# Second feed-forward matmul: finer hand-off of the high fp16 part and reordered high/low products on the tensor engine

A Trainium2 kernel in raw Bass, reviewed for correctness before it was run.

## The reference

~~~python
import numpy as np
import jax
import jax.numpy as jnp
def _softmax(x, axis=-1):
    return jax.nn.softmax(x, axis=axis)
def _gelu(x):
    return jax.nn.gelu(x, approximate=True)
def _silu(x):
    return jax.nn.silu(x)
def _sigmoid(x):
    return jax.nn.sigmoid(x)
def _layernorm(x, axis=-1, eps=1e-05):
    m = jnp.mean(x, axis=axis, keepdims=True)
    v = jnp.var(x, axis=axis, keepdims=True)
    return (x - m) / jnp.sqrt(v + eps)
def _scatter_add(tgt, idx, src, axis=0):
    return tgt.at[idx].add(src)
def _segment_sum(src, seg, n):
    return jax.ops.segment_sum(src, seg, n)
kernel_name = 'mk_xattn_ffn_d1_seqx_r4_3e3110'
def setup_inputs(seed: int=0):
    np.random.seed(seed)
    _w = jnp.asarray
    def _rec_inputs():
        import jax
        import jax.numpy as jnp
        _rk = jax.random.key(seed)
        x = 7.22e-05 + 1 * jax.random.normal(jax.random.fold_in(_rk, 1), (1, 2048, 256), jnp.float32)
        _lenS = 2048 - jax.random.randint(jax.random.fold_in(_rk, 7), (1,), 0, max(1, 2048 // 4) + 1, jnp.int32)
        _lenS2 = 1601 - jax.random.randint(jax.random.fold_in(_rk, 8), (1,), 0, max(1, 1601 // 4) + 1, jnp.int32)
        _ctx_1024P = jax.random.normal(jax.random.fold_in(_rk, 11), (1, 16, 256), jnp.float32)
        _ctx_1024c = jax.random.dirichlet(jax.random.fold_in(_rk, 511), 0.3 * jnp.ones((16,), jnp.float32), (1, 1601))
        _ctx_1024t = jnp.einsum('bsk,bkd->bsd', _ctx_1024c, _ctx_1024P)
        _ctx_1024t = _ctx_1024t * jax.lax.rsqrt(jnp.mean(jnp.square(_ctx_1024t)) + 1e-12) * 0.953939
        ctx_1024 = 4.13588e-05 + 0.999923 * (_ctx_1024t + 0.3 * jax.random.normal(jax.random.fold_in(_rk, 611), (1, 1601, 256), jnp.float32))
        return (x, ctx_1024)
    x, ctx_1024 = _rec_inputs()
    def _L0_xattn_setup():
        import math
        import jax, jax.numpy as jnp
        import numpy as np
        H = 16
        D_MODEL = 256
        DK = D_MODEL // H
        K_FACTOR = 2
        def _time_delay_agg_inference(v, corr):
            B, _, _, L = v.shape
            top_k = min(int(K_FACTOR * math.log(L)), L)
            mean_value = jnp.mean(corr, axis=(1, 2))
            weights, delay = jax.lax.top_k(mean_value, top_k)
            tmp_corr = jax.nn.softmax(weights, axis=-1)
            idx = (delay[:, :, None] + jnp.arange(L)) % L
            gathered = jnp.take_along_axis(v[:, None], idx[:, :, None, None, :], axis=-1)
            return jnp.einsum('bk,bkhdl->bhdl', tmp_corr, gathered)
        key = jax.random.key(seed)
        ks = jax.random.split(key, 11)
        B, L, D = (4, 512, D_MODEL)
        s = 1.0 / math.sqrt(D)
        return {'queries': jax.random.normal(ks[0], (B, L, D), jnp.float32), 'keys': jax.random.normal(ks[1], (B, L, D), jnp.float32), 'values': jax.random.normal(ks[2], (B, L, D), jnp.float32), 'Wq': jax.random.normal(ks[3], (D, H * DK), jnp.float32) * s, 'bq': jnp.zeros((H * DK,), jnp.float32), 'Wk': jax.random.normal(ks[4], (D, H * DK), jnp.float32) * s, 'bk': jnp.zeros((H * DK,), jnp.float32), 'Wv': jax.random.normal(ks[5], (D, H * DK), jnp.float32) * s, 'bv': jnp.zeros((H * DK,), jnp.float32), 'Wo': jax.random.normal(ks[6], (H * DK, D), jnp.float32) * s, 'bo': jnp.zeros((D,), jnp.float32)}
    _L0_xattn_all = _L0_xattn_setup()
    _L0_xattn_in = {k: v for k, v in _L0_xattn_all.items() if k in ('Wq', 'bq', 'Wk', 'bk', 'Wv', 'bv', 'Wo', 'bo')}
    del _L0_xattn_all
    def _L0_ffn_setup():
        import jax, jax.numpy as jnp
        import numpy as np
        def _ste(w, w_q):
            return w + jax.lax.stop_gradient(w_q - w)
        def quantize_w8_per(w, axis):
            amax = jnp.clip(jnp.max(jnp.abs(w), axis=axis, keepdims=True), 1e-08, None)
            scale = 127.0 / amax
            w_q = jnp.clip(jnp.round(w * scale), -128.0, 127.0) / scale
            return _ste(w, w_q)
        def quantize_a16(x):
            amax = jnp.clip(jnp.max(jnp.abs(x)), 1e-08, None)
            scale = 32767.0 / amax
            x_q = jnp.clip(jnp.round(x * scale), -32768.0, 32767.0) / scale
            return _ste(x, x_q)
        key = jax.random.key(seed)
        k1, k2, k3 = jax.random.split(key, 3)
        d_model, d_ff = (256, 1024)
        x = jax.random.normal(k1, (4, 512, d_model), dtype=jnp.float32)
        W_in = jax.random.normal(k2, (d_model, d_ff), dtype=jnp.float32) / np.sqrt(d_model)
        b_in = jnp.zeros((d_ff,), dtype=jnp.float32)
        W_out = jax.random.normal(k3, (d_ff, d_model), dtype=jnp.float32) / np.sqrt(d_ff)
        b_out = jnp.zeros((d_model,), dtype=jnp.float32)
        return {'x': x, 'W_in': W_in, 'b_in': b_in, 'W_out': W_out, 'b_out': b_out}
    _L0_ffn_all = _L0_ffn_setup()
    _L0_ffn_in = {k: v for k, v in _L0_ffn_all.items() if k in ('W_in', 'b_in', 'W_out', 'b_out')}
    del _L0_ffn_all
    return {'x': x, 'ctx_1024': ctx_1024, 'L0_xattn_Wq': _L0_xattn_in['Wq'], 'L0_xattn_bq': _L0_xattn_in['bq'], 'L0_xattn_Wk': _L0_xattn_in['Wk'], 'L0_xattn_bk': _L0_xattn_in['bk'], 'L0_xattn_Wv': _L0_xattn_in['Wv'], 'L0_xattn_bv': _L0_xattn_in['bv'], 'L0_xattn_Wo': _L0_xattn_in['Wo'], 'L0_xattn_bo': _L0_xattn_in['bo'], 'L0_ffn_W_in': _L0_ffn_in['W_in'], 'L0_ffn_b_in': _L0_ffn_in['b_in'], 'L0_ffn_W_out': _L0_ffn_in['W_out'], 'L0_ffn_b_out': _L0_ffn_in['b_out']}
def reference(x, ctx_1024, L0_xattn_Wq, L0_xattn_bq, L0_xattn_Wk, L0_xattn_bk, L0_xattn_Wv, L0_xattn_bv, L0_xattn_Wo, L0_xattn_bo, L0_ffn_W_in, L0_ffn_b_in, L0_ffn_W_out, L0_ffn_b_out):
    import jax
    import jax.numpy as jnp
    def _L0_xattn_ref(queries, keys, values, Wq, bq, Wk, bk, Wv, bv, Wo, bo):
        import math
        import jax, jax.numpy as jnp
        import numpy as np
        H = 16
        D_MODEL = 256
        DK = D_MODEL // H
        K_FACTOR = 2
        def _time_delay_agg_inference(v, corr):
            B, _, _, L = v.shape
            top_k = min(int(K_FACTOR * math.log(L)), L)
            mean_value = jnp.mean(corr, axis=(1, 2))
            weights, delay = jax.lax.top_k(mean_value, top_k)
            tmp_corr = jax.nn.softmax(weights, axis=-1)
            idx = (delay[:, :, None] + jnp.arange(L)) % L
            gathered = jnp.take_along_axis(v[:, None], idx[:, :, None, None, :], axis=-1)
            return jnp.einsum('bk,bkhdl->bhdl', tmp_corr, gathered)
        B, Lq, _ = queries.shape
        Lk = keys.shape[1]
        q = (queries @ Wq + bq).reshape(B, Lq, H, DK)
        k = (keys @ Wk + bk).reshape(B, Lk, H, DK)
        v = (values @ Wv + bv).reshape(B, Lk, H, DK)
        if Lq > Lk:
            pad = ((0, 0), (0, Lq - Lk), (0, 0), (0, 0))
            k = jnp.pad(k, pad)
            v = jnp.pad(v, pad)
        else:
            k = k[:, :Lq]
            v = v[:, :Lq]
        qt = jnp.transpose(q, (0, 2, 3, 1))
        kt = jnp.transpose(k, (0, 2, 3, 1))
        vt = jnp.transpose(v, (0, 2, 3, 1))
        qf = jnp.fft.rfft(qt)
        kf = jnp.fft.rfft(kt)
        c = qf.real * kf.real + 1j * -(qf.imag * kf.imag)
        corr = jnp.fft.irfft(c, n=Lq).astype(qt.dtype)
        agg = _time_delay_agg_inference(vt, corr)
        out = jnp.transpose(agg, (0, 3, 1, 2)).reshape(B, Lq, H * DK)
        return out @ Wo + bo
    def _L0_ffn_ref(x, W_in, b_in, W_out, b_out):
        import jax, jax.numpy as jnp
        import numpy as np
        def _ste(w, w_q):
            return w + jax.lax.stop_gradient(w_q - w)
        def quantize_w8_per(w, axis):
            amax = jnp.clip(jnp.max(jnp.abs(w), axis=axis, keepdims=True), 1e-08, None)
            scale = 127.0 / amax
            w_q = jnp.clip(jnp.round(w * scale), -128.0, 127.0) / scale
            return _ste(w, w_q)
        def quantize_a16(x):
            amax = jnp.clip(jnp.max(jnp.abs(x)), 1e-08, None)
            scale = 32767.0 / amax
            x_q = jnp.clip(jnp.round(x * scale), -32768.0, 32767.0) / scale
            return _ste(x, x_q)
        W_in_sim = quantize_w8_per(W_in, axis=0)
        W_out_sim = quantize_w8_per(W_out, axis=1)
        x_sim = quantize_a16(x)
        hidden = jax.nn.gelu(x_sim @ W_in_sim + b_in, approximate=False)
        hidden_sim = quantize_a16(hidden)
        out = hidden_sim @ W_out_sim + b_out
        return out
    x = x + _L0_xattn_ref(_layernorm(x, axis=-1), ctx_1024, ctx_1024, L0_xattn_Wq, L0_xattn_bq, L0_xattn_Wk, L0_xattn_bk, L0_xattn_Wv, L0_xattn_bv, L0_xattn_Wo, L0_xattn_bo)
    x = x + _L0_ffn_ref(_layernorm(x, axis=-1), L0_ffn_W_in, L0_ffn_b_in, L0_ffn_W_out, L0_ffn_b_out)
    return x
_drawn_inputs = setup_inputs
def setup_inputs(seed=0):
    import zlib
    import numpy as np
    out = dict(_drawn_inputs(seed))
    spreads = {'L0_xattn_bq': (0.0, 0.1),
     'L0_xattn_bk': (0.0, 0.1),
     'L0_xattn_bv': (0.0, 0.1),
     'L0_xattn_bo': (0.0, 0.1),
     'L0_ffn_b_in': (0.0, 0.1),
     'L0_ffn_b_out': (0.0, 0.1)}
    factors = {}
    for name, (base, spread) in spreads.items():
        noise = np.random.default_rng([zlib.crc32(name.encode()), seed]).standard_normal(out[name].shape)
        drawn = base * np.exp(spread * noise) if base else spread * noise
        out[name] = jnp.asarray(drawn.astype(out[name].dtype))
    for name, factor in factors.items():
        out[name] = (out[name] * factor).astype(out[name].dtype)
    return out
~~~

## The kernel before

This version passed the check below.

Parts that the change does not touch are left out, as marked.

~~~python
import concourse.bass as bass
from concourse import mybir
from contextlib import ExitStack
import numpy as np
T = 2048
TC = 1601
D = 256
FF = 1024
NA, NB = 128, 16
NS, NG, NJ = 64, 16, 4
NM = 32
TOPK = int(2 * np.log(T))
AF = TC // NB
def shape_tables():
    a, b = np.arange(NA), np.arange(NB)
    F = np.zeros((NA, NS, 2))
    for s in range(NS):
        F[:, s, 0] = np.cos(2 * np.pi * ((s * a) % NA) / NA)
        F[:, s, 1] = -np.sin(2 * np.pi * ((s * a) % NA) / NA)
    F[:, 0, 1] = 1.0 - 2.0 * (a % 2)
    U = np.zeros((NS, NM, NB, 2))
    V = np.zeros((NS, NM, NB, 2))
    sign = np.ones((NS, NM))
    for s in range(NS):
        for m in range(NM):
            k, part = m // 2, m % 2
            if s:
                f, w = s + NA * k, 2
            elif k == 0:
                f, w, part, src = (T // 2) * part, 1, 0, 0
            elif k < 8:
                f, w, src = NA * k, 2, 0
            else:
                f, w, src = NA // 2 + NA * (k - 8), 2, 1
            th = 2 * np.pi * ((f * b) % T) / T
            c, n = np.cos(th), -np.sin(th)
            if s:
                U[s, m, :, 0], U[s, m, :, 1] = (c, -n) if part == 0 else (n, c)
            else:
                U[s, m, :, src] = c if part == 0 else n
            V[s, m] = U[s, m] * w / T
            if part:
                sign[s, m] = 1.0 if f > T // 2 else -1.0
    P = V * (sign / D)[:, :, None, None]
    UR, UI, W = np.zeros_like(U), np.zeros_like(U), np.zeros_like(V)
    for m in range(NM):
        UR[:, m], UI[:, m] = U[:, m - m % 2], U[:, m - m % 2 + 1]
        W[:, m] = -V[:, m + 1] if m % 2 == 0 else V[:, m - 1]
    UR[0, 1], UI[0, 0:2], W[0, 0:2] = U[0, 1], 0, 0
    rows = [AF + 1 if x < TC - AF * NB else AF for x in range(NB)]
    ind = np.stack([F[0:rows[x]].sum(0) for x in range(NB)], 1)
    def by_row(x):
        return x.reshape(NG, NJ, NM, 32).transpose(1, 2, 0, 3).reshape(128, -1)
    out = {
        "F": F.reshape(NA, 128),
# ... lines 56 to 62 left out
        "G": np.concatenate([np.tile(np.eye(NG), (NJ, 1)), np.zeros((64, NG))], 0),
# ... lines 64 to 71 left out
    for k, x in out.items():
        at[k] = (pos, pos + x.shape[1])
        pos += x.shape[1]
    return np.concatenate(list(out.values()), 1).astype(np.float32), at
def build(nc, x, ctx_in, wqT, wkT, wvT, wo, winT, wout, cols, rows, tab, out, at):
    f32, bf16, f16 = mybir.dt.float32, mybir.dt.bfloat16, mybir.dt.float16
    ALU, ACT, AX = mybir.AluOpType, mybir.ActivationFunctionType, mybir.AxisListType
    MAGIC = 12582912.0
    TAKEN = -3.3e38
    NCONST = tab.shape[1]
    es = ExitStack()
    with es:
        SL = 4096
        arena = es.enter_context(nc.sbuf_tensor("arena", [128, 9 * SL], f32))
        def slot(n, cols=SL, skip=0):
            return arena[:, n * SL + skip:n * SL + skip + cols]
        xs = slot(0)
        cx = slot(1)
        xh = slot(2)
        xt = slot(3)
        BU = slot(4, 2048).rearrange("p (g c) -> p g c", g=NG)
        NM_ = slot(4, 2048, 2048).rearrange("p (g c) -> p g c", g=NG)
        BUT = slot(3, 2048).rearrange("p (g c) -> p g c", g=NG)
        MIX = slot(3, 2048, 2048).rearrange("p (g c) -> p g c", g=NG)
# ... lines 96 to 99 left out
        H = arena[:, 1 * SL:5 * SL].rearrange("p (f t) -> p f t", f=8)
        Hhi = arena[:, 6 * SL:8 * SL].bitcast(f16).rearrange("p (f t) -> p f t", f=8)
        Hlo5 = slot(5).bitcast(f16).rearrange("p (f t) -> p f t", f=4)
        Hlo8 = slot(8).bitcast(f16).rearrange("p (f t) -> p f t", f=4)
        yhi = slot(5, 2048).bitcast(bf16).rearrange("p (h t) -> p h t", h=2)
        ylo = slot(5, 2048, 2048).bitcast(bf16).rearrange("p (h t) -> p h t", h=2)
        def sb(name, shape, dt=f32):
            return es.enter_context(nc.sbuf_tensor(name, shape, dt))
        tabs = sb("tabs", [128, NCONST])
        def tb(name, p=128):
            return tabs[0:p, at[name][0]:at[name][1]]
        def tb3(name):
            return tb(name).rearrange("p (g c) -> p g c", g=NG)
        wqT_s, wkT_s, wvT_s, wo_s = (slot(6, 512, 512 * i).rearrange("p (h n) -> p h n", h=2) for i in range(4))
        wqk, wvo = sb("wqk", [128, 2, D]), sb("wvo", [128, 2, D])
# ... lines 115 to 126 left out
        wtmp = scr[:, 3, 0:D]
        gram = scr[:, 0, 0:512].rearrange("p (g c) -> p g c", g=NG)
        pr1 = scr[:, 0, 512:1024].rearrange("p (g c) -> p g c", g=NG)
        pr2 = scr[:, 1, 0:512].rearrange("p (g c) -> p g c", g=NG)
        own = scr[0:NS, 1, 512:1024]
        ownq = scr[0:NS, 3, 256:768]
        ins = sb("ins", [NS, NM])
        sm = sb("sm", [128, 704])
        sq = [0]
        def small(n, p=128):
            sq[0] += n
            return sm[0:p, sq[0] - n:sq[0]]
        eps, one, posM, mhalf, ve = *(small(1) for _ in range(4)), small(4)
        bqk, bqbk, qb, qbs = small(2), small(1), small(16), small(16)
        st = small(96).rearrange("p (b k) -> p b k", b=NB)
        mv = small(32).rearrange("p (b k) -> p b k", b=NB)
        sd, rs, nt, nmr = small(16), small(16), small(16), small(16)
        warm = small(2)
        ab, mean, ex, wn, eq, pre, gone = (small(16) for _ in range(7))
        negmx, zr, rz, eqrow, neq = (small(1) for _ in range(5))
        m16 = small(16, NB)
        v16, exv, eqv = small(16), small(16), small(16)
        cand = scr[0:NB, 2, 0:256]
        left = scr[0:NB, 2, 256:256 + 128]
        left2 = scr[:, 2, 512:512 + 256]
        r1, r2 = small(16), small(16)
        wx, wm, wom = small(8), small(8), small(8)
        rf, hrf, wg, rwg = small(8), small(8), small(1), small(1)
        ss1, ss2 = small(8), small(8)
        ym, hm, am, yb, hb = small(4), small(17), small(1), small(1), small(1)
        ysc, hsc, sc1, sc2 = small(1), small(1), small(8), small(1)
        a1, a2, a3 = small(1, 1), small(1, 1), small(1, 1)
        ones = sb("ones", [128, 128])
        inv = sb("inv", [1, 128])
        identb = sb("identb", [128, 128], bf16)
        ps = es.enter_context(nc.psum_tensor("ps", [128, 8, 512], f32))
        def sem(name):
            return es.enter_context(nc.semaphore(name))
        names = ("ld_F ld_wqk ld_tab ld_wv ld_win ld_wout ld_col ld_row "
                 "pe dve_link act_link pool_const bu_ready bo_ready bt_zero x2b_ready nz_ready "
                 "xh_a xh_d qt_ready wqk_ready qc_ready bkb_ready qb_ready ownq_ready qbs_ready wvo_ready bvo_ready bvb_ready gram_a gram_d ab_ready own_ready "
                 "mean_ready cand_ready v16_ready ex_ready eq_ready wn_ready "
                 "w1_ready vh_ready mix_ready bt_ready w2_ready nm_ready os_a os_d x2_d x2_ready sd_ready "
                 "var_ready rs_ready y_a y_d yt_ready am_ready a1_ready ysc_ready winq_ready "
                 "wom_ready wg_ready rf_ready yu_ready yhi_ready yq_ready h_ready hm_ready ha_ready hsc_ready "
                 "yq_scale hu_a hu_d nm_a nm_c hhi_ready hq_ready o_ready out_done ct_ready ones_ready rs2_ready pool_chain xt_a xt_d identb_ready").split()
        S = {n: sem(n) for n in names}
        ld_ctx = [sem(f"ld_ctx{i}") for i in range(5)]
        ld_rest = sem("ld_rest")
        ld_xs = [sem(f"ld_x{i}") for i in range(4)]
        spec_in = [sem(f"spec_in{i}") for i in range(8)]
        spec_sw = [sem(f"spec_sw{i}") for i in range(4)]
        OPENED = 2
        def x2_by(i):
            return (S["x2_d"], i + 1) if i < OPENED else (S["x2_ready"], i - OPENED + 1)
        order = []
        order += [("HT", 0)] + [("CD", i) for i in range(8)] + [("GG", 0), ("SM", 0)]
        order += [("XD", i) for i in range(4)] + [("WVO", 0)] + [("XD", i) for i in range(4, 8)] + [("BVO", 0)] + [("QP", i) for i in range(8)]
        order += [("QB1", 0), ("GR", 0), ("GR", 1), ("QB2", 0), ("GR", 2), ("GR", 3), ("UU", 0), ("WB", 0), ("WB", 1)]
        order += [("VP", 0), ("IN", 0), ("VP", 1), ("ME", 0), ("TM", 0), ("VP", 2), ("BC", 0)]
        order += [("VP", 3), ("EQ", 0), ("VP", 4), ("W1", 0), ("W2", 0), ("VP", 5), ("VP", 6)]
        order += [("MX", 0), ("MX", 1), ("VP", 7), ("OO", 0), ("OO", 1), ("MX", 2), ("MX", 3)]
        order += [("OO", i) for i in range(2, 8)] + [("IV", i) for i in range(8)]
        for i in range(0, 8, 2):
            order += [("TY", i), ("TY", i + 1), ("HT", 1 + i // 2)]
        order += [("AM1", 0), ("AM2", 0), ("HT", 5)]
        order += [("M1", i) for i in range(8)] + [("WG1", 0)] + [("M1", i) for i in range(8, 16)] + [("WG2", 0)]
        order += [("M1", i) for i in range(16, 32)] + [("HT", 6), ("HM1", 0), ("HM2", 0), ("HT", 7)]
        order += [("M2", i) for i in range(8)]
        nth = {u: n for n, u in enumerate(order)}
        emptied = {
            "HT": lambda i: [],
            "CD": lambda i: [(S["ct_ready"], i + 1)],
            "GG": lambda i: [(S["wqk_ready"], 1)],
            "SM": lambda i: [(S["qc_ready"], 1)],
            "QB1": lambda i: [(S["ownq_ready"], 1)],
            "QB2": lambda i: [(S["qbs_ready"], 1)],
            "XD": lambda i: [(S["xt_a" if i % 2 == 0 else "xt_d"], i // 2 + 1)],
            "QP": lambda i: [(S["qt_ready"], i + 1)],
            "GR": lambda i: [(S["gram_a"], i + 1), (S["gram_d"], i + 1)],
            "WVO": lambda i: [(S["wvo_ready"], 1)],
            "BVO": lambda i: [(S["bvo_ready"], 1)],
            "UU": lambda i: [(S["ab_ready"], 1)],
            "VP": lambda i: [(S["vh_ready"], i + 1)],
            "IN": lambda i: [(S["own_ready"], 1)],
            "ME": lambda i: [(S["mean_ready"], 1)],
            "MX": lambda i: [(S["mix_ready"], i + 1)],
            "WG1": lambda i: [(S["wg_ready"], 1)],
            "WG2": lambda i: [(S["rf_ready"], 1)],
            "WB": lambda i: [(S["winq_ready"], i + 1)],
            "TM": lambda i: [(S["cand_ready"], 1)],
# ... lines 218 to 220 left out
            "W2": lambda i: [(S["w2_ready"], 2)],
            "OO": lambda i: [(S["os_a" if i % 2 == 0 else "os_d"], i // 2 + 1)],
            "IV": lambda i: [x2_by(i)],
            "TY": lambda i: [(S["yt_ready"], i + 1)],
# ... lines 225 to 228 left out
            "HM2": lambda i: [(S["hsc_ready"], 1)],
            "M2": lambda i: [(S["o_ready"], i + 1)],
        }
        ACT_SHARE = (2, 3, 3, 2)
        DVE_ROUNDS = (0, 1, 3, 5, 8, 10, 12)
        def piece(h, n):
            return h[:, n % 8, 1024 * (n // 8):1024 * (n // 8) + 1024]
        def rounded_by(n):
            before = sum(k <= n for k in DVE_ROUNDS)
            return (S["hu_d"], before) if n in DVE_ROUNDS else (S["hu_a"], n + 1 - before)
        def bank(stage, i):
            return ps[:, nth[stage, i] % 8, :]
        def filled(eng, stage, i):
            eng.wait_ge(S["pe"], nth[stage, i] + 1)
        def take_bank(pe, stage, i):
            n = nth[stage, i]
            if n >= 8:
                prev, k = order[n - 8]
                for s, v in emptied[prev](k):
                    pe.wait_ge(s, v)
            return bank(stage, i)
        block = es.enter_context(nc.Block())
        @block.sync
        def _(sp):
# ... lines 253 to 277 left out
            for i in range(8):
                sp.wait_ge(S["os_a" if i % 2 == 0 else "os_d"], i // 2 + 1)
                for g in (2 * i, 2 * i + 1) if i % 2 else (2 * i,) if i else ():
                    sp.dma_start(or3[8 * g:8 * g + 8], os3[:, g, :]).then_inc(spec_in[i], 16)
                if i == 1:
# ... lines 283 to 285 left out
            for i in range(8):
                sp.wait_ge(S["o_ready"], i + 1)
                sp.dma_start(o3[:, 512 * i:512 * i + 512], xs[:, 512 * i:512 * i + 512]).then_inc(S["out_done"], 16)
            sp.wait_ge(S["out_done"], 8 * 16)
        def reciprocal_root(e, lo, hi, chain, first):
            r, n_, w = rs[:, lo:hi], nt[:, lo:hi], mv[:, lo:hi, 1]
# ... lines 292 to 294 left out
            chain(e.scalar_tensor_tensor(out=r, in0=n_, scalar=1.5, in1=r, op0=ALU.add, op1=ALU.mult))
            return e.scalar_tensor_tensor(out=nmr[:, lo:hi], in0=mv[:, lo:hi, 0], scalar=-1.0, in1=r,
                                          op0=ALU.mult, op1=ALU.mult)
        @block.gpsimd
        def _(pool):
            g = nc.gpsimd
            chained = [0]
            def chain(ins_):
                chained[0] += 1
                ins_.then_inc(S["pool_chain"], 1)
                pool.wait_ge(S["pool_chain"], chained[0])
            g.memset(ones[:], 1.0).then_inc(S["ones_ready"], 1)
            pool.wait_ge(S["ones_ready"], 1)
            g.memset(one, 1.0)
            g.memset(inv[:], 1.0 / 32767.0)
# ... lines 310 to 315 left out
            pool.wait_ge(S["ld_tab"], 16)
            g.tensor_copy(identb[:], tb("I")).then_inc(S["identb_ready"], 1)
            pool.wait_ge(S["identb_ready"], 1)
            filled(pool, "QP", 7)
            g.memset(BUT, 0.0).then_inc(S["bt_zero"], 1)
# ... lines 321 to 338 left out
            chain(g.tensor_tensor(nmr[:, q], mv[:, q, 0], rs[:, q], ALU.mult))
            g.tensor_scalar(nmr[:, q], nmr[:, q], -1.0, None, ALU.mult).then_inc(S["rs2_ready"], 1)
            pool.wait_ge(S["rs2_ready"], 1)
            x3 = xs.rearrange("p (b d) -> p b d", b=NB)
            pool.wait_ge(S["yq_ready"], 4)
            g.tensor_tensor(x3, x3, rowv[:, D:2 * D].unsqueeze(1).to_broadcast([128, NB, D]), ALU.add).then_inc(S["x2b_ready"], 1)
        def spread(buf, h, bq):
            v = buf[:, h * 2048:(h + 1) * 2048].rearrange("p (s b r) -> p b s r", b=NB, r=2)
            return v[:, 4 * bq:4 * bq + 4]
        @block.scalar
        def _(act):
# ... lines 350 to 357 left out
            for i in range(8):
                filled(act, "CD", i)
                a.copy(spread(ct, i % 2, i // 2), bank("CD", i).rearrange("p (b s r) -> p b s r", b=4, r=2)).then_inc(S["ct_ready"], 1)
            x3 = xs.rearrange("p (b d) -> p b d", b=NB)
            xh3 = xh.rearrange("p (b d) -> p b d", b=NB)
# ... lines 363 to 375 left out
            link(a.copy(bqbk, bank("SM", 0)[:, D + 2:D + 3]))
            a.mul(bqk, bank("SM", 0)[:, D:D + 2], float(NA)).then_inc(S["qc_ready"], 1)
            normalise_x(1)
            for i in range(0, 8, 2):
# ... lines 380 to 382 left out
                filled(act, "XD", i)
                a.copy(spread(xt, 0, i // 2), bank("XD", i).rearrange("p (b s r) -> p b s r", b=4, r=2)).then_inc(S["xt_a"], 1)
            filled(act, "BVO", 0)
            a.copy(bvo[:], bank("BVO", 0)[:, 0:D]).then_inc(S["bvo_ready"], 1)
# ... lines 387 to 391 left out
            for i in range(8):
# ... lines 393 to 396 left out
                if c == 0:
                    a.activation(dst[:, 0:32:2], src[:, 0:32:2], ACT.Identity, bias=bqk[:, h:h + 1])
                    a.copy(dst[:, 1:32:2], src[:, 1:32:2])
                    a.copy(dst[:, 32:512], src[:, 32:512]).then_inc(S["qt_ready"], 1)
                else:
                    a.copy(dst, src).then_inc(S["qt_ready"], 1)
            for i in range(4):
# ... lines 404 to 417 left out
            act.wait_ge(S["v16_ready"], 1)
            link(a.mul(negmx, v16[:, 0:1], -1.0))
            a.activation(exv[:, 0:TOPK], v16[:, 0:TOPK], ACT.Exp, bias=negmx, accum_out=zr)
            a.activation(ex, mean, ACT.Exp, bias=negmx).then_inc(S["ex_ready"], 1)
# ... lines 422 to 425 left out
            def place(h):
                act.wait_ge(S["nm_c"], h + 1)
                gs = slice(8 * h, 8 * h + 8)
                for j in (0, 1):
                    q = slice(32 * j, 32 * j + 32)
                    ins_ = a.copy(NM_[q, gs, q].rearrange("p g (r b) -> p g b r", r=2),
                                  pr1[q, gs].rearrange("p g (b r) -> p g b r", r=2))
                ins_.then_inc(S["nm_a"], 1)
            place(0)
            mixed(0, 1)
# ... lines 436 to 447 left out
            def normalise(k):
                act.wait_ge(*(S["rs2_ready"], 1) if k == 2 else (S["rs_ready"], 4 if k == 3 else 3))
                for b in range(4 * k, 4 * k + ACT_SHARE[k]):
                    ins_ = a.activation(y3[:, b, :], x3[:, b, :], ACT.Identity, bias=nmr[:, b:b + 1], scale=rs[:, b:b + 1])
                ins_.then_inc(S["y_a"], 1)
            def x2_copy(*units):
                for i in units:
                    filled(act, "IV", i)
                    a.copy(xs[:, 512 * i:512 * i + 512], bank("IV", i)).then_inc(S["x2_ready"], 1)
            def deviation(lo, hi):
                act.wait_ge(S["var_ready"], hi + 2)
                a.activation(sd[:, 4 * lo:4 * hi], mv[:, 4 * lo:4 * hi, 1], ACT.Sqrt, bias=eps).then_inc(S["sd_ready"], 1)
            x2_copy(2, 3, 4)
            deviation(0, 2)
            x2_copy(5)
            normalise(0)
            x2_copy(6)
            normalise(1)
            x2_copy(7)
            transposed(0)
            deviation(3, 4)
            normalise(2)
            transposed(1)
            normalise(3)
            transposed(2)
            transposed(3)
            a.activation(warm[:, 1:2], one, ACT.Gelu)
            act.wait_ge(S["yq_scale"], 1)
            act.wait_ge(S["yt_ready"], 8)
            yt3 = qt.rearrange("p (h t) -> p h t", h=2)
            for h in range(2):
                a.mul(yhi[:, h, 0:512], yt3[:, h, 0:512], ysc).then_inc(S["yhi_ready"], 1)
            for c in range(1, 4):
                a.mul(yhi[:, :, 512 * c:512 * c + 512], yt3[:, :, 512 * c:512 * c + 512], ysc)\
                 .then_inc(S["yhi_ready"], 1)
            act.wait_ge(S["ysc_ready"], 1)
            for n in range(32):
                c, f = n // 8, n % 8
                filled(act, "M1", n)
                a.activation(H[:, f, 512 * c:512 * c + 512], bank("M1", n), ACT.Gelu,
                             bias=colv[:, 6 + f:7 + f], scale=sc1[:, f:f + 1]).then_inc(S["h_ready"], 1)
            act.wait_ge(S["hsc_ready"], 1)
            def rounded(n):
                if n >= 4:
                    act.wait_ge(S["hq_ready"], n - 3)
                a.activation(scr[:, n % 4, :], piece(H, n),
                             ACT.Identity, bias=posM, scale=hsc).then_inc(S["hu_a"], 1)
            def high(n):
                a.mul(piece(Hhi, n), piece(H, n), hrf[:, n % 8:n % 8 + 1]).then_inc(S["hhi_ready"], 1)
            for n in range(16):
                high(n)
                if n < 15 and n + 1 not in DVE_ROUNDS:
                    rounded(n + 1)
        @block.vector
        def _(dve):
            v = nc.vector
            linked = [0]
            def link(ins_):
                linked[0] += 1
                ins_.then_inc(S["dve_link"], 1)
                dve.wait_ge(S["dve_link"], linked[0])
            x3 = xs.rearrange("p (b d) -> p b d", b=NB)
            xh3 = xh.rearrange("p (b d) -> p b d", b=NB)
            def vproj(i):
                filled(dve, "VP", i)
                for k in range(2):
                    gg = 2 * i + k
                    ins_ = v.scalar_tensor_tensor(out=xh[:, 256 * gg:256 * gg + 256], in0=bvo[:],
                                                  scalar=tb("IND")[:, gg:gg + 1],
                                                  in1=bank("VP", i)[:, 256 * k:256 * k + 256],
                                                  op0=ALU.mult, op1=ALU.add)
                ins_.then_inc(S["vh_ready"], 1)
            def spread_bins(dst, src):
                return v.tensor_tensor(dst.rearrange("s (g b r) -> s g b r", g=NG, r=2),
                                       src[0:NS, 0:NM].rearrange("s (r b) -> s b r", r=2).unsqueeze(1).to_broadcast([NS, NG, NB, 2]),
                                       tb("G", NS).unsqueeze(2).unsqueeze(3).to_broadcast([NS, NG, NB, 2]), ALU.mult)
            def normalise_x(k):
                dve.wait_ge(S["sd_ready"], k + 1)
                reciprocal_root(v, 8 * k, 8 * k + 8, link, v.reciprocal(rs[:, 8 * k:8 * k + 8], sd[:, 8 * k:8 * k + 8])).then_inc(S["rs_ready"], 1)
                for b in range(8 * k, 8 * k + 4):
                    ins_ = v.tensor_scalar(xh3[:, b, :], x3[:, b, :], mv[:, b, 0:1], rs[:, b:b + 1], ALU.subtract, ALU.mult)
                ins_.then_inc(S["xh_d"], 1)
            dve.wait_ge(S["ld_col"], 16)
            v.tensor_copy(bkb, colv[:, 0:2].unsqueeze(2).to_broadcast([128, 2, 128])).then_inc(S["bkb_ready"], 1)
            v.tensor_copy(bvb, colv[:, 4:6].unsqueeze(2).to_broadcast([128, 2, 128])).then_inc(S["bvb_ready"], 1)
            def statistics_x(*chunks):
                for i in chunks:
                    dve.wait_ge(ld_xs[i], 16)
                    for b in range(4 * i, 4 * i + 4):
                        ins_ = v.bn_stats(st[:, b, :], x3[:, b, :])
                    if i % 2:
                        link(ins_)
                        for b in range(4 * i - 4, 4 * i + 4):
                            ins_ = v.bn_aggr(mv[:, b, :], st[:, b, :])
# ... lines 542 to 548 left out
            for k in range(1, 8, 2):
                filled(dve, "XD", k)
                v.tensor_copy(spread(xt, 1, k // 2), bank("XD", k).rearrange("p (b s r) -> p b s r", b=4, r=2))\
                 .then_inc(S["xt_d"], 1)
            dve.wait_ge(S["qc_ready"], 1)
            dve.wait_ge(S["xh_a"], 2)
# ... lines 555 to 632 left out
            for h in range(2):
# ... lines 634 to 640 left out
                link(v.tensor_tensor(pr2[:, gs], tb3("W")[:, gs], r2[:, gs].unsqueeze(2).to_broadcast([128, 8, 32]), ALU.mult))
                v.tensor_tensor(pr1[:, gs], pr1[:, gs], pr2[:, gs], ALU.add).then_inc(S["nm_c"], 1)
                dve.wait_ge(S["nm_c"], h + 1)
                for j in (2, 3):
                    q = slice(32 * j, 32 * j + 32)
# ... lines 646 to 648 left out
                if h == 0:
                    vproj(4)
                    vproj(5)
                else:
                    vproj(6)
                    vproj(7)
# ... lines 655 to 693 left out
            def largest(k):
                dve.wait_ge(S["y_a"], k + 1)
                dve.wait_ge(S["y_d"], k + 1)
                return v.tensor_reduce(ym[:, k:k + 1], y3[:, 4 * k:4 * k + 4, :].rearrange("p b d -> p (b d)"), AX.X,
                                       ALU.max, apply_absolute_value=True)
            statistics(0)
# ... lines 700 to 705 left out
            statistics(3)
            dve.wait_ge(S["rs2_ready"], 1)
            normalise(2)
            roots(3, 4, 4)
# ... lines 710 to 717 left out
            link(v.tensor_scalar(yb, bank("AM2", 0)[:, 0:1], 1e-8 / 32767.0, None, ALU.max))
            v.reciprocal(ysc, yb).then_inc(S["yq_scale"], 1)
            dve.wait_ge(S["yq_scale"], 1)
            dve.wait_ge(S["yt_ready"], 8)
            yt3 = qt.rearrange("p (h t) -> p h t", h=2)
# ... lines 723 to 738 left out
            for n in range(16):
# ... lines 740 to 743 left out
                if n == 8:
# ... lines 745 to 747 left out
                    v.tensor_scalar(rf, wom, rwg, None, ALU.mult).then_inc(S["rf_ready"], 1)
                for k in ((0, 2),) if n < 15 else ((0, 1), (1, 1)):
                    dve.wait_ge(S["h_ready"], 2 * n + k[0] + k[1])
                    ins_ = v.tensor_reduce(hm[:, n + k[0]:n + k[0] + 1], H[:, f + k[0]:f + k[0] + k[1], 512 * c:512 * c + 512],
# ... lines 752 to 758 left out
            link(v.reciprocal(hsc, hb))
            v.tensor_scalar(hrf, rf, hsc, None, ALU.mult).then_inc(S["hsc_ready"], 1)
            def rounded(n):
                if n >= 4:
                    dve.wait_ge(S["hq_ready"], n - 3)
                v.tensor_scalar(scr[:, n % 4, :], piece(H, n), hsc, MAGIC, ALU.mult, ALU.add).then_inc(S["hu_d"], 1)
            def low(n):
                f = n % 8
                dve.wait_ge(S["hhi_ready"], n + 1)
                dve.wait_ge(*rounded_by(n))
                part = (Hlo5 if f < 4 else Hlo8)[:, f % 4, 1024 * (n // 8):1024 * (n // 8) + 1024]
                v.scalar_tensor_tensor(out=part, in0=scr16[:, n % 4, :], scalar=rf[:, f:f + 1], in1=piece(Hhi, n),
                                       op0=ALU.mult, op1=ALU.subtract).then_inc(S["hq_ready"], 1)
            def final(i):
                filled(dve, "M2", i)
                v.scalar_tensor_tensor(out=xs[:, 512 * i:512 * i + 512], in0=bank("M2", i), scalar=sc2,
                                       in1=xs[:, 512 * i:512 * i + 512], op0=ALU.mult, op1=ALU.add)\
                 .then_inc(S["o_ready"], 1)
            rounded(0)
            link(v.tensor_scalar(sc2, hb, 1.0 / 127.0, None, ALU.mult))
# ... lines 779 to 789 left out
        def _(pe):
            t = nc.tensor
            F = tb("F")
            def done(ins_):
                ins_.then_inc(S["pe"], 1)
            def keep_clock(i, n):
# ... lines 796 to 798 left out
                done(last)
            pe.wait_ge(S["ones_ready"], 1)
            keep_clock(0, 16)
            pe.wait_ge(S["ld_F"], 16)
            pe.wait_ge(ld_ctx[4], 16)
            for i in range(8):
# ... lines 805 to 808 left out
                for k in range(4):
                    if i == 0 and k == 2:
                        pe.wait_ge(ld_rest, 16)
                    b = 4 * bq + k
                    n = AF + 1 if b < TC - AF * NB else AF
                    last = t.matmul(o[:, 128 * k:128 * k + 128], cx[0:n, 256 * b + 128 * h:256 * b + 128 * h + 128],
                                    F[0:n, :], start=True, stop=True)
# ... lines 816 to 843 left out
            for i in range(8):
# ... lines 845 to 853 left out
                if h == 0:
                    pe.wait_ge(S["xh_a" if bq % 2 else "xh_d"], bq // 2 + 1)
                o = take_bank(pe, "XD", i)
                for k in range(4):
# ... lines 858 to 866 left out
            pe.wait_ge(S["wqk_ready"], 1)
            pe.wait_ge(S["xt_a"], 4)
            pe.wait_ge(S["xt_d"], 4)
            for i in range(8):
                h, c = i // 4, i % 4
# ... lines 872 to 892 left out
            def second_step(i):
                pe.wait_ge(S["gram_a"], i + 1)
                pe.wait_ge(S["gram_d"], i + 1)
                for g in range(4 * i, 4 * i + 4):
                    last = t.matmul(bank("UU", 0)[:, 32 * g:32 * g + 32], BU[:, g, :], gram[:, g, :], start=True, stop=True)
                return last
            pe.wait_ge(S["ct_ready"], 8)
            gramian(0)
            gramian(1)
# ... lines 902 to 911 left out
            done(second_step(3))
            pe.wait_ge(S["identb_ready"], 1)
            for h in range(2):
                o = take_bank(pe, "WB", h).bitcast(bf16)
# ... lines 916 to 952 left out
            def mix(*units):
                for i in units:
                    pe.wait_ge(S["nm_ready"], i // 2 + 1)
                    pe.wait_ge(S["nm_a"], i // 2 + 1)
                    o = take_bank(pe, "MX", i)
                    for m in range(4):
# ... lines 959 to 983 left out
            for i in range(8):
                pe.wait_ge(spec_in[i], 32 if i % 2 else 16)
            for i in range(4):
                pe.wait_ge(spec_sw[i], 16)
            for i in range(8):
                o = take_bank(pe, "IV", i) if i < OPENED else bank("IV", i)
                done(t.matmul(o, tb("FT"), ct[:, 512 * i:512 * i + 512], start=(i < OPENED), stop=True))
            for i in range(8):
# ... lines 992 to 1003 left out
            o = take_bank(pe, "AM1", 0)
            done(t.transpose(o[0:1, 0:128], am, tb("I")))
            pe.wait_ge(S["a1_ready"], 1)
            o = take_bank(pe, "AM2", 0)
            done(t.matmul(o[:, 0:1], inv[:], a2, start=True, stop=True))
            keep_clock(5, 8)
            pe.wait_ge(S["winq_ready"], 2)
            def hidden_units(n, count, c, f):
                o = [take_bank(pe, "M1", n + k) for k in range(count)]
                for h in range(2):
                    pe.wait_ge(S["yhi_ready"], h + 1 if c == 0 else c + 2)
                    for k in range(count):
                        fs = slice(128 * (f + k), 128 * (f + k) + 128)
                        t.matmul(o[k], winq[:, h, fs], yhi[:, h, 512 * c:512 * c + 512], start=(h == 0), stop=False)
                pe.wait_ge(S["yq_ready"], c + 1)
                for k in range(count):
                    for h in range(2):
                        fs = slice(128 * (f + k), 128 * (f + k) + 128)
                        last = t.matmul(o[k], winq[:, h, fs], ylo[:, h, 512 * c:512 * c + 512], start=False, stop=(h == 1))
                    done(last)
            hidden_units(0, 4, 0, 0)
            for n in range(4, 32):
                if n == 8:
                    pe.wait_ge(S["wom_ready"], 1)
                    o = take_bank(pe, "WG1", 0)
                    done(t.transpose(o[0:1, 0:128], wg, tb("I")))
                if n == 16:
                    pe.wait_ge(S["wg_ready"], 1)
                    o = take_bank(pe, "WG2", 0)
                    done(t.matmul(o[:, 0:1], ones[0:1, :], a1, start=True, stop=True))
                hidden_units(n, 1, n // 8, n % 8)
            keep_clock(6, 16)
            pe.wait_ge(S["hm_ready"], 1)
            o = take_bank(pe, "HM1", 0)
            done(t.transpose(o[0:1, 0:128], am, tb("I")))
            pe.wait_ge(S["ha_ready"], 1)
            o = take_bank(pe, "HM2", 0)
            done(t.matmul(o[:, 0:1], inv[:], a3, start=True, stop=True))
            keep_clock(7, 8)
            def product(o, k, part, c, f, start=False, stop=False):
                t0 = 128 * (8 * c + k)
                return t.matmul(o[k // 2][:, 256 * (k % 2):256 * (k % 2) + 256], part[:, t0:t0 + 128], woutq[:, f, :],
                                start=start, stop=stop)
            for c in range(2):
                o = [take_bank(pe, "M2", 4 * c + k) for k in range(4)]
                for f in range(7):
                    for part, ready in ((Hhi[:, f], S["hhi_ready"]), ((Hlo5 if f < 4 else Hlo8)[:, f % 4], S["hq_ready"])):
                        pe.wait_ge(ready, 8 * c + f + 1)
                        for k in range(8):
                            product(o, k, part, c, f, start=(f == 0 and k % 2 == 0 and ready is S["hhi_ready"]))
                pe.wait_ge(S["hhi_ready"], 8 * c + 8)
                pe.wait_ge(S["hq_ready"], 8 * c + 8)
                for k in range(8):
                    product(o, k, Hhi[:, 7], c, 7)
                    last = product(o, k, Hlo8[:, 3], c, 7, stop=(k % 2 == 1))
                    if k % 2:
                        done(last)
def kernel(x, ctx_1024, L0_xattn_Wq, L0_xattn_bq, L0_xattn_Wk, L0_xattn_bk, L0_xattn_Wv, L0_xattn_bv,
           L0_xattn_Wo, L0_xattn_bo, L0_ffn_W_in, L0_ffn_b_in, L0_ffn_W_out, L0_ffn_b_out):
    import concourse.bacc as bacc
    from concourse.bass_utils import run_bass_kernel_spmd
    def cols(v):
        return np.asarray(v).reshape(-1, 128).T
    tab, at = shape_tables()
    arrays = {
        "x": x, "ctx_in": ctx_1024, "wqT": np.asarray(L0_xattn_Wq).T, "wkT": np.asarray(L0_xattn_Wk).T,
        "wvT": np.asarray(L0_xattn_Wv).T,
        "wo": L0_xattn_Wo, "winT": np.asarray(L0_ffn_W_in).T, "wout": L0_ffn_W_out,
        "cols": np.concatenate([cols(L0_xattn_bk), cols(L0_xattn_bq), cols(L0_xattn_bv), cols(L0_ffn_b_in)], 1),
        "rows": np.concatenate([np.asarray(L0_xattn_bo), np.asarray(L0_ffn_b_out)])[None],
        "tab": tab,
    }
    arrays = {k: np.ascontiguousarray(v) for k, v in arrays.items()}
    nc = bacc.Bacc("TRN2", target_bir_lowering=False, num_devices=1)
    aps = {k: nc.dram_tensor(k + "_dram", v.shape, mybir.dt.from_np(v.dtype), kind="ExternalInput").ap()
           for k, v in arrays.items()}
    out = nc.dram_tensor("out_dram", (1, T, D), mybir.dt.float32, kind="ExternalOutput").ap()
    build(nc, out=out, at=at, **aps)
    r = run_bass_kernel_spmd(nc, [{k + "_dram": v for k, v in arrays.items()}], core_ids=[0])
    return r.results[0]["out_dram"]
~~~

## The change

The second feed-forward product sums a high and a low fp16 part of the hidden activations, made by the scalar and vector engines while the tensor engine consumes them. The change lets the tensor engine start earlier: the first high piece is written in two halves, and a new semaphore `hhi_first` announces the first half. The products are also skewed, so that the high products of piece `f` are issued before the low products of piece `f - 1`. This gives the vector engine more time to finish each low part before the tensor engine needs it.

~~~diff
--- before.py
+++ after.py
@@ -168,9 +168,9 @@
                  "mean_ready cand_ready v16_ready ex_ready eq_ready wn_ready "
                  "w1_ready vh_ready mix_ready bt_ready w2_ready nm_ready os_a os_d x2_d x2_ready sd_ready "
                  "var_ready rs_ready y_a y_d yt_ready am_ready a1_ready ysc_ready winq_ready "
                  "wom_ready wg_ready rf_ready yu_ready yhi_ready yq_ready h_ready hm_ready ha_ready hsc_ready "
-                 "yq_scale hu_a hu_d nm_a nm_c hhi_ready hq_ready o_ready out_done ct_ready ones_ready rs2_ready pool_chain xt_a xt_d identb_ready").split()
+                 "yq_scale hhi_first hu_a hu_d nm_a nm_c hhi_ready hq_ready o_ready out_done ct_ready ones_ready rs2_ready pool_chain xt_a xt_d identb_ready").split()
         S = {n: sem(n) for n in names}
         ld_ctx = [sem(f"ld_ctx{i}") for i in range(5)]
         ld_rest = sem("ld_rest")
         ld_xs = [sem(f"ld_x{i}") for i in range(4)]
@@ -492,8 +492,12 @@
                     act.wait_ge(S["hq_ready"], n - 3)
                 a.activation(scr[:, n % 4, :], piece(H, n),
                              ACT.Identity, bias=posM, scale=hsc).then_inc(S["hu_a"], 1)
             def high(n):
+                if n == 0:
+                    a.mul(piece(Hhi, 0)[:, 0:512], piece(H, 0)[:, 0:512], hrf[:, 0:1]).then_inc(S["hhi_first"], 1)
+                    a.mul(piece(Hhi, 0)[:, 512:1024], piece(H, 0)[:, 512:1024], hrf[:, 0:1]).then_inc(S["hhi_ready"], 1)
+                    return
                 a.mul(piece(Hhi, n), piece(H, n), hrf[:, n % 8:n % 8 + 1]).then_inc(S["hhi_ready"], 1)
             for n in range(16):
                 high(n)
                 if n < 15 and n + 1 not in DVE_ROUNDS:
@@ -1045,13 +1049,26 @@
                 return t.matmul(o[k // 2][:, 256 * (k % 2):256 * (k % 2) + 256], part[:, t0:t0 + 128], woutq[:, f, :],
                                 start=start, stop=stop)
             for c in range(2):
                 o = [take_bank(pe, "M2", 4 * c + k) for k in range(4)]
-                for f in range(7):
-                    for part, ready in ((Hhi[:, f], S["hhi_ready"]), ((Hlo5 if f < 4 else Hlo8)[:, f % 4], S["hq_ready"])):
-                        pe.wait_ge(ready, 8 * c + f + 1)
-                        for k in range(8):
-                            product(o, k, part, c, f, start=(f == 0 and k % 2 == 0 and ready is S["hhi_ready"]))
+                def high_products(f):
+                    if c == 0 and f == 0:
+                        pe.wait_ge(S["hhi_first"], 1)
+                    else:
+                        pe.wait_ge(S["hhi_ready"], 8 * c + f + 1)
+                    for k in range(8):
+                        if c == 0 and f == 0 and k == 4:
+                            pe.wait_ge(S["hhi_ready"], 1)
+                        product(o, k, Hhi[:, f], c, f, start=(f == 0 and k % 2 == 0))
+                def low_products(f):
+                    pe.wait_ge(S["hq_ready"], 8 * c + f + 1)
+                    for k in range(8):
+                        product(o, k, (Hlo5 if f < 4 else Hlo8)[:, f % 4], c, f)
+                high_products(0)
+                for f in range(1, 7):
+                    high_products(f)
+                    low_products(f - 1)
+                low_products(6)
                 pe.wait_ge(S["hhi_ready"], 8 * c + 8)
                 pe.wait_ge(S["hq_ready"], 8 * c + 8)
                 for k in range(8):
                     product(o, k, Hhi[:, 7], c, 7)
~~~

## The check

The check is the build for the chip, then a run in the instruction-level simulator with its race detector on. The run must end, and the outputs must be finite and agree with the reference within bounds. The ways it can end:

A. it passes
B. a data race: two accesses to the same memory (SBUF, PSUM or DRAM) that nothing orders, a PSUM bank conflict among them
C. a semaphore race: a wait that different increments can meet, or an increment or clear that is not ordered with a wait and can change what the wait sees
D. deadlock or hang: instructions wait on each other for ever, whether the build finds the cycle, the simulator stops, or the run times out
E. NaN or inf turns up in an output or on the way
F. wrong values: finite, but they differ from the reference by more than the check allows
G. a read of memory that was never written or still holds another tile's data, or an access out of bounds
H. the build refuses the kernel: no space, an operand or instruction that the hardware rules do not allow, or a check of the builder such as low-precision accumulation
I. the chip stops the program with an error

## The review, before the run

**First half of Hhi.** `high(0)` writes `piece(Hhi, 0)[:, 0:512]` and raises `hhi_first`. It then writes columns 512:1024 and raises `hhi_ready`. The tensor engine waits for `hhi_first` at 1 and issues k = 0..3. With c = 0, `t0 = 128 * k`, so those products read columns 0 to 511 and stay inside the announced half. Before k = 4 it waits for `hhi_ready` at 1, and k = 4..7 read columns 512 to 1023. The concurrent ACT write and PE reads are byte-disjoint on each partition.

**Vector reader.** `low(0)` reads all of `piece(Hhi, 0)` after `dve.wait_ge(S["hhi_ready"], n + 1)`. Only the second half raises that semaphore, but both halves come from ACT in order. The passing version already signals only the last of several ACT writes, as in the three writes to `dst` before `qt_ready` and in `normalise`.

**Counts.** `hhi_ready` gets one increment from `high(0)`, because of the early `return`, and one from each of n = 1..15. That makes 16. The largest waits are `8 * c + 8` = 16 on PE and `n + 1` = 16 on DVE. `hhi_first` has one increment and one wait at 1. `hq_ready` is untouched, with a largest PE wait of 16. About 108 semaphores are in use, below the 256 on the core, of which some are reserved.

**Coverage of products.** The order is high 0, then high f and low f-1 for f = 1..6, then low 6, then the tail with high 7 and low 7. Each of the eight high and eight low parts appears once per c. `low_products` selects `Hlo5` for f < 4 and `Hlo8` otherwise, with `f % 4`, as before. Its wait of `8 * c + f + 1` matches `low(n)` for n = 8c + f.

**PSUM accumulation.** Two k share a bank, in column halves 0:256 and 256:512. `start` is set only for f = 0 with k even, in the high pass. k = 0 clears the bank's bits and overwrites, and k = 1 finds clear bits and overwrites its own half. This is the rule on the Trainium skill's PSUM page. The added wait falls between k = 3 and k = 4, which is a bank boundary. The low 0 products come after all high 0 and high 1 products, so they add onto written data.

**Banks.** `take_bank` is still called at the top of each c. M2 0..3 take over from M1 28..31, and M2 4..7 from HT6, HM1, HM2 and HT7. DVE's `final` for c = 0 reads banks other than those c = 1 writes. `done` still fires four times per c, in unit order.

**Deadlock.** The skew makes low f-1 wait behind `hhi_ready` for f. ACT reaches `high(f)` after `rounded(f)` at the latest, which needs `hq_ready` at f - 3, hence only `low(f-4)`. Neither `high`, `low` nor `rounded` waits for PE. Only `final` does. Finishing c = 0 still needs exactly `hhi_ready` 8 and `hq_ready` 8, as before, so a `final(0..3)` placed in the unshown DVE loop cannot newly block.

**Other operands.** `woutq` has no wait of its own in this loop. Any ordering it took through ACT's first `hhi_ready` also holds through `hhi_first`, since both follow `act.wait_ge(S["hsc_ready"], 1)`. `hrf` is covered by the same wait. The `scr` ring, `n % 4` against `hq_ready` at n - 3, is unchanged.

**Build and numerics.** `piece(...)` is a two-dimensional view, so slicing `[:, 0:512]` is legal and the f16 start stays aligned. The nested functions use the current `c` and `o` and are called inside the same trip. Only the fp32 summation order changes.

The least trusted place is the split first piece, where DVE learns of the first half only through the later ACT instruction. In-order ACT closes it.

A 94%, B 2%, C 1%, D 1%, E 0.3%, F 1%, G 0.2%, H 0.4%, I 0.1%

Forecast: A

## The result

The version passed the check.

## Which parts matter

Each of these was run through the same check:

- the change without its part at lines 496 to 496 (from `a.mul(piece(Hhi, n), piece(H, n), hrf[:, n % 8:n % 8 + 1]).then_inc(S[`) of the kernel before: deadlocked ("DeadlockException: Deadlock detected! / simulate(): machine quiescent with 45 timeline(s) still parked — deadlock: /   core 0 I-1837: parked on DeviceAcquire { device: Engine { engine: PE, component: WAIT_STAGE }, role: OTHER, parts: DeviceParts { mask: 65535, mode: 0 } }")
- the change without its part at lines 1049 to 1053 (from `for f in range(7):`) of the kernel before: passed the check

## Why

**The new semaphore has exactly one producer and one consumer.** On the scalar engine, `high(0)` writes columns 0:512 of piece 0 with `.then_inc(S["hhi_first"], 1)`. On the tensor engine, `high_products(0)` in trip c = 0 does `pe.wait_ge(S["hhi_first"], 1)`. The run without the part at line 496 shows that these two belong together. There `high(0)` raises only `hhi_ready`, no other line raises `hhi_first`, and the run deadlocked.

In code order, the tensor engine's wait stands at the head of the c = 0 products, after the banks of M2 units 0 to 3 are taken. Its missing increment would have come from the scalar engine's first `high` call. This is a wait with no producer, not a cycle. The tool message shows an instruction parked on the PE's `WAIT_STAGE`. It does not name the semaphore, so that link comes from the code.

**The tensor engine reads each half only after its own announcement.** In `product`, `t0 = 128 * (8 * c + k)`. With c = 0, k = 0..3 read columns 0 to 511, and k = 4..7 read 512 to 1023. The wait `if c == 0 and f == 0 and k == 4: pe.wait_ge(S["hhi_ready"], 1)` sits exactly at column 512. Testing `k == 5` instead would let product 4 read columns 512 to 639 unannounced, a race between ACT and PE (not run).

**The vector engine hears only of the second half.** `low(0)` reads all of `piece(Hhi, 0)` after `dve.wait_ge(S["hhi_ready"], n + 1)`. The first half is covered because both halves come from the scalar engine in order. The run without the part at lines 1049 to 1053 tests this hand-off with the old tensor-engine loop. The split stays, `hhi_first` is raised with no waiter, and the check passes.

**The `hhi_ready` count stays at 16.** One increment comes from the second half of piece 0 and fifteen from n = 1..15. The early `return` in `high` keeps it so. Without it, piece 0 would raise the semaphore twice, and every later wait could pass one piece early (not run).

**The skewed order keeps the sums right.** Every high and low part is used once per c: high 0, then high f with low f - 1 for f = 1..6, then low 6, then part 7 in the tail. `start=(f == 0 and k % 2 == 0)` lies only in the high pass, which opens each bank. By the Trainium skill's PSUM page, that matmul clears the written-bits of the whole bank, and the odd k then overwrites its own columns. Setting `start` on the odd k as well would clear the even half's bits, and its next product would overwrite the first sum (not run).

**The skew adds no cycle.** Low f - 1 now waits behind `hhi_ready` for f. With f counted over all sixteen pieces, the scalar engine reaches `high(f)` after needing at most `hq_ready` at f - 3, which the vector engine supplies. None of `high`, `low` and `rounded` waits for the tensor engine.

**Not settled.** The only run with the skew but without the split kept the wait on `hhi_first` and deadlocked, so the skew is not tested apart from the split. No timing is shown, so the gain is unknown. Where the vector engine calls `final` is not printed, so its interleaving rests on the pass and on unchanged completion conditions for each c.

## On a chip

The pass leaves open whether, on a chip, the scalar engine's first half-write has landed whenever its second half-write signals completion. The Trainium skill's TensorE page says the ScalarE queue is strict FIFO, but nothing shown measures that hand-off. The gain in time is also open, as no timing is shown.

## The review in hindsight

The forecast was right. The deciding step was the match of counts and columns: "`hhi_first` has one increment and one wait at 1", together with "k = 4..7 read columns 512 to 1023" behind the second wait. The run without the scalar-engine part confirms that the single increment is load-bearing, since that version deadlocks.

The review named as least trusted "the split first piece, where DVE learns of the first half only through the later ACT instruction". The run that keeps the split under the old tensor-engine loop exercises that place, and it passed.

The deadlock argument, that "Neither `high`, `low` nor `rounded` waits for PE", covered the reordered waits. The PSUM step was also sound: `start` only in the high pass, for even k, with the low products after it. No real flaw shows against these results.

## What to carry to other kernels

When a signal is split so that a consumer can start sooner, match every new wait with a line that raises its semaphore: with the producer's half left out, this kernel deadlocked, while the version with an increment that nothing waits for passed the check. Map the consumer's loop index to the columns it reads and check that the second wait comes no later than the first read past the split. When accumulating matmuls are reordered, make sure the one with the start flag still comes first in each PSUM bank, because it clears the written-bits of the whole bank in the quadrants it writes.
